# Bucketed self-attention and ternary gated feed-forward block with layernorm residuals

A Trainium2 kernel in Tile, and a series of changes to it. Each change is traced through the code, then its result is given.

The kernel handles 16 batches of 512 rows. A main loop of 1024 iterations takes one 128-row score tile of one head each: `scores` forms a bf16 three-part product on the TensorEngine, `coeff` builds the bucket factor, and `logits` multiplies the two into an `l` tile of `lpool` and keeps row maxima in an `mx` tile. The rest of each batch's computation (`prep`, `softmax`, `residual`, `ffn`, `finish`) is written as Python generators, which `Threads.run` advances once per iteration by priority, slot delays and a matmul credit. Five PSUM banks, `b0` to `b4`, are handed out by name and returned with `th.free`; the scores use three further PSUM slots. Semaphores between writers and readers of a tile are generated, and the order in which the code first writes the tiles of one tag fixes the order in which they take their slots.

## The reference

~~~python
import numpy as np
import jax
import jax.numpy as jnp
def _softmax(x, axis=-1):
    return jax.nn.softmax(x, axis=axis)
def _gelu(x):
    return jax.nn.gelu(x, approximate=True)
def _silu(x):
    return jax.nn.silu(x)
def _sigmoid(x):
    return jax.nn.sigmoid(x)
def _layernorm(x, axis=-1, eps=1e-05):
    m = jnp.mean(x, axis=axis, keepdims=True)
    v = jnp.var(x, axis=axis, keepdims=True)
    return (x - m) / jnp.sqrt(v + eps)
def _scatter_add(tgt, idx, src, axis=0):
    return tgt.at[idx].add(src)
def _segment_sum(src, seg, n):
    return jax.ops.segment_sum(src, seg, n)
kernel_name = 'mk_sandwich_d1_jaxref_r8_681cf9'
def setup_inputs(seed: int=0):
    np.random.seed(seed)
    _w = jnp.asarray
    def _L0_attn_setup():
        import jax, jax.numpy as jnp
        import numpy as np
        H = 16
        NB = 64
        NH = 6
        key = jax.random.key(seed)
        k = jax.random.split(key, 6)
        E = 128
        B, S = (2, 256)
        return {'x': jax.random.normal(k[0], (B, S, E), jnp.float32), 'Wq': jax.random.normal(k[1], (E, E), jnp.float32) * E ** (-0.5), 'bq': jax.random.normal(k[2], (E,), jnp.float32) * 0.02, 'Wv': jax.random.normal(k[3], (E, E), jnp.float32) * E ** (-0.5), 'bv': jax.random.normal(k[4], (E,), jnp.float32) * 0.02, 'hyperplanes': jax.random.normal(k[5], (E // H + 1, NH), jnp.float32)}
    _L0_attn_in = _L0_attn_setup()
    def _L0_ffn_setup():
        import jax, jax.numpy as jnp
        import numpy as np
        D_IN, D_HID = (128, 512)
        def _ternary(key, shape):
            return jax.random.randint(key, shape, -1, 2).astype(jnp.float32)
        def _tlin(x, w, s):
            return jnp.einsum('bsi,oi->bso', x, w) * s
        key = jax.random.key(seed)
        ks = jax.random.split(key, 12)
        inv = lambda fan: 1.0 / np.sqrt(fan).astype(np.float32)
        return {'x': jax.random.normal(ks[0], (4, 256, D_IN), dtype=jnp.float32), 'w1_w': _ternary(ks[1], (D_HID, D_IN)), 'w1_s': jax.random.uniform(ks[2], (D_HID,), dtype=jnp.float32) * inv(D_IN), 'w2_w': _ternary(ks[3], (D_HID, D_IN)), 'w2_s': jax.random.uniform(ks[4], (D_HID,), dtype=jnp.float32) * inv(D_IN), 'h1_w': _ternary(ks[5], (D_HID, D_HID)), 'h1_s': jax.random.uniform(ks[6], (D_HID,), dtype=jnp.float32) * inv(D_HID), 'h2_w': _ternary(ks[7], (D_HID, D_HID)), 'h2_s': jax.random.uniform(ks[8], (D_HID,), dtype=jnp.float32) * inv(D_HID), 'w3_w': _ternary(ks[9], (D_IN, D_HID)), 'w3_s': jax.random.uniform(ks[10], (D_IN,), dtype=jnp.float32) * inv(D_HID)}
    _L0_ffn_in = _L0_ffn_setup()
    _d = {'L0_attn_x': _L0_attn_in['x'], 'L0_attn_Wq': _L0_attn_in['Wq'], 'L0_attn_bq': _L0_attn_in['bq'], 'L0_attn_Wv': _L0_attn_in['Wv'], 'L0_attn_bv': _L0_attn_in['bv'], 'L0_attn_hyperplanes': _L0_attn_in['hyperplanes'], 'L0_ffn_w1_w': _L0_ffn_in['w1_w'], 'L0_ffn_w1_s': _L0_ffn_in['w1_s'], 'L0_ffn_w2_w': _L0_ffn_in['w2_w'], 'L0_ffn_w2_s': _L0_ffn_in['w2_s'], 'L0_ffn_h1_w': _L0_ffn_in['h1_w'], 'L0_ffn_h1_s': _L0_ffn_in['h1_s'], 'L0_ffn_h2_w': _L0_ffn_in['h2_w'], 'L0_ffn_h2_s': _L0_ffn_in['h2_s'], 'L0_ffn_w3_w': _L0_ffn_in['w3_w'], 'L0_ffn_w3_s': _L0_ffn_in['w3_s']}
    _x0 = _d['L0_attn_x']
    _d['L0_attn_x'] = jax.random.normal(jax.random.fold_in(jax.random.key(seed), 1), (16, 512, 128), dtype=_x0.dtype)
    del _x0
    return _d
def reference(L0_attn_x, L0_attn_Wq, L0_attn_bq, L0_attn_Wv, L0_attn_bv, L0_attn_hyperplanes, L0_ffn_w1_w, L0_ffn_w1_s, L0_ffn_w2_w, L0_ffn_w2_s, L0_ffn_h1_w, L0_ffn_h1_s, L0_ffn_h2_w, L0_ffn_h2_s, L0_ffn_w3_w, L0_ffn_w3_s):
    def _L0_attn_ref(x, Wq, bq, Wv, bv, hyperplanes):
        import jax, jax.numpy as jnp
        import numpy as np
        H = 16
        NB = 64
        NH = 6
        B, S, E = x.shape
        Dh = E // H
        q = (x @ Wq.T + bq).reshape(B, S, H, Dh)
        v = (x @ Wv.T + bv).reshape(B, S, H, Dh)
        qa = jnp.concatenate([q, jnp.ones((B, S, H, 1), q.dtype)], axis=-1)
        proj = jnp.einsum('bshe,en->bshn', qa, hyperplanes)
        bits = (proj >= 0).astype(jnp.int32)
        buckets = jnp.einsum('bshn,n->bsh', bits, 2 ** jnp.arange(NH, dtype=jnp.int32))
        b_hs = buckets.transpose(0, 2, 1)
        q = q.transpose(0, 2, 1, 3)
        v = v.transpose(0, 2, 1, 3)
        scores = jnp.einsum('bhsd,bhtd->bhst', q, q) / jnp.sqrt(jnp.float32(E))
        same = (b_hs[:, :, :, None] == b_hs[:, :, None, :]).astype(scores.dtype)
        coeff = NB - 2 + same
        attn = jax.nn.softmax(scores * coeff, axis=-1)
        out = jnp.einsum('bhst,bhtd->bhsd', attn, v)
        return out.transpose(0, 2, 1, 3).reshape(B, S, E)
    def _L0_ffn_ref(x, w1_w, w1_s, w2_w, w2_s, h1_w, h1_s, h2_w, h2_s, w3_w, w3_s):
        import jax, jax.numpy as jnp
        import numpy as np
        D_IN, D_HID = (128, 512)
        def _ternary(key, shape):
            return jax.random.randint(key, shape, -1, 2).astype(jnp.float32)
        def _tlin(x, w, s):
            return jnp.einsum('bsi,oi->bso', x, w) * s
        h = jax.nn.silu(_tlin(x, w1_w, w1_s)) * _tlin(x, w2_w, w2_s)
        h = jax.nn.gelu(_tlin(h, h1_w, h1_s), approximate=False)
        h = jax.nn.gelu(_tlin(h, h2_w, h2_s), approximate=False)
        return _tlin(h, w3_w, w3_s)
    x = L0_attn_x
    x = x + _layernorm(_L0_attn_ref(_layernorm(x, axis=-1), L0_attn_Wq, L0_attn_bq, L0_attn_Wv, L0_attn_bv, L0_attn_hyperplanes), axis=-1)
    x = x + _layernorm(_L0_ffn_ref(_layernorm(x, axis=-1), L0_ffn_w1_w, L0_ffn_w1_s, L0_ffn_w2_w, L0_ffn_w2_s, L0_ffn_h1_w, L0_ffn_h1_s, L0_ffn_h2_w, L0_ffn_h2_s, L0_ffn_w3_w, L0_ffn_w3_s), axis=-1)
    return x
_drawn_inputs = setup_inputs
def setup_inputs(seed=0):
    import zlib
    import numpy as np
    out = dict(_drawn_inputs(seed))
    spreads = {}
    factors = {'L0_attn_bv': 3.199}
    for name, (base, spread) in spreads.items():
        noise = np.random.default_rng([zlib.crc32(name.encode()), seed]).standard_normal(out[name].shape)
        drawn = base * np.exp(spread * noise) if base else spread * noise
        out[name] = jnp.asarray(drawn.astype(out[name].dtype))
    for name, factor in factors.items():
        out[name] = (out[name] * factor).astype(out[name].dtype)
    return out
~~~

## The kernel

This version passes the check below.

~~~python
import math
from contextlib import ExitStack
import concourse.bass as bass
import concourse.tile as tile
from concourse import mybir
from concourse.bass import ts
from concourse.masks import make_identity
from concourse._compat import with_exitstack
F32 = mybir.dt.float32
BF16 = mybir.dt.bfloat16
AF = mybir.ActivationFunctionType
ALU = mybir.AluOpType
AX = mybir.AxisListType
PSUM = bass.MemoryType.PSUM
DRAM = bass.MemoryType.DRAM
P = 128
EPS = 1e-5
NBKT = 64
class Threads:
    def __init__(self, banks):
        self.banks = list(banks)
        self.all = []
        self.slot = 0
        self.credit = 0.0
    def spawn(self, gen, prio):
        self.all.append([prio, len(self.all), gen, None, None])
        self.all.sort(key=lambda t: (t[0], t[1]))
    def free(self, name):
        assert name not in self.banks
        self.banks.append(name)
    def _step(self, t, value=None):
        try:
            t[3] = t[2].send(value)
        except StopIteration:
            self.all.remove(t)
            return False
        if isinstance(t[3], (int, float)):
            t[3] = ("at", self.slot + t[3])
        return True
    def run(self, credit, cap=1.2):
        self.credit = min(self.credit + credit, cap if credit < 100 else credit)
        for t in list(self.all):
            alive = True
            while alive:
                want = t[3]
                if want is None:
                    alive = self._step(t)
                elif callable(want):
                    if not want():
                        break
                    alive = self._step(t)
                elif want[0] == "at":
                    if self.slot < want[1]:
                        break
                    alive = self._step(t)
                else:
                    if self.credit <= 0 or (want[0] == "bank" and not self.banks):
                        break
                    self.credit -= want[1]
                    alive = self._step(
                        t, self.banks.pop(0) if want[0] == "bank" else None
                    )
        self.slot += 1
@with_exitstack
def tile_lsh_attention_ffn(
    ctx: ExitStack,
    tc: tile.TileContext,
    x: bass.AP,
    wq_t: bass.AP,
    bq: bass.AP,
    wv_t: bass.AP,
    bv: bass.AP,
    hyper: bass.AP,
    w1_t: bass.AP,
    w1_s: bass.AP,
    w2_t: bass.AP,
    w2_s: bass.AP,
    h1_t: bass.AP,
    h1_s: bass.AP,
    h2_t: bass.AP,
    h2_s: bass.AP,
    w3_t: bass.AP,
    w3_s: bass.AP,
    out: bass.AP,
):
    nc = tc.nc
    B, S, E = x.shape
    NH = hyper.shape[1]
    DH = hyper.shape[0] - 1
    H = E // DH
    HID = w1_t.shape[1]
    NT = S // P
    NC = HID // P
    GH = 4
    NG = H // GH
    Q = P // GH
    DA = DH + 1
    NP = 3
    KS = NP * NP * DH
    BR, BC, BP = 3, 172, 174
    SCALE = 1.0 / math.sqrt(E)
    PAIR = 2
    SLOTS = H * NT
    N = B * SLOTS
    const = ctx.enter_context(tc.tile_pool(name="const", bufs=1))
    p1 = ctx.enter_context(tc.tile_pool(name="p1", bufs=1))
    p2 = ctx.enter_context(tc.tile_pool(name="p2", bufs=2))
    lpool = ctx.enter_context(tc.tile_pool(name="lpool", bufs=8))
    ps_s = ctx.enter_context(tc.tile_pool(name="ps_s", bufs=3, space=PSUM))
    ps_b = ctx.enter_context(tc.tile_pool(name="ps_b", bufs=1, space=PSUM))
    dram = ctx.enter_context(tc.tile_pool(name="dram", bufs=2, space=DRAM))
    th = Threads(["b0", "b1", "b2", "b3", "b4"])
    def bank(tag, name):
        return ps_b.tile([P, 512], F32, tag=tag, name=name)
    def load_x(b, what):
        xt = p2.tile([P, NT, E], F32, tag=f"xt{what}", name=f"xt{what}_{b}", bufs=1)
        nc.sync.dma_start(out=xt, in_=x[b].rearrange("(p t) e -> p t e", t=NT))
        return xt
    xt0 = load_x(0, "a")
    wq_sb = const.tile([E, E], F32, name="wq_sb")
    nc.scalar.dma_start(out=wq_sb, in_=wq_t)
    wv_sb = const.tile([E, E], F32, name="wv_sb")
    nc.scalar.dma_start(out=wv_sb, in_=wv_t)
    bv_sb = const.tile([P, E], F32, name="bv_sb")
    nc.scalar.dma_start(out=bv_sb, in_=bv.partition_broadcast(P))
    bq_sb = const.tile([E, 1], F32, name="bq_sb")
    nc.sync.dma_start(out=bq_sb, in_=bq.unsqueeze(1), allow_slow_non_contiguous=True)
    hp_sb = const.tile([E, H, NH], F32, name="hp_sb")
    nc.vector.memset(hp_sb, 0.0)
    hb_sb = const.tile([H * NH, 1], F32, name="hb_sb")
    for h in range(H):
        nc.sync.dma_start(
            out=hp_sb[h * DH : (h + 1) * DH, h, :], in_=hyper[0:DH, :]
        )
        nc.sync.dma_start(
            out=hb_sb[h * NH : (h + 1) * NH, :],
            in_=hyper[DH].unsqueeze(1),
            allow_slow_non_contiguous=True,
        )
    ident = const.tile([P, P], F32, name="ident")
    make_identity(nc, ident)
    mhalf = const.tile([P, NT], F32, name="mhalf")
    nc.gpsimd.memset(mhalf, -0.5)
    eps = const.tile([P, 1], F32, name="eps")
    nc.gpsimd.memset(eps, EPS)
    pwf = const.tile([H * NH, H], F32, name="pwf")
    nc.vector.memset(pwf, 0.0)
    idh = ident[0 : H * NH, 0 : H * NH].rearrange("r (h n) -> r h n", n=NH)
    for n in range(NH):
        nc.vector.scalar_tensor_tensor(
            pwf, idh[:, :, n], float(2**n), pwf, op0=ALU.mult, op1=ALU.add
        )
    pw = const.tile([H * NH, H], BF16, name="pw")
    nc.vector.tensor_copy(pw, pwf)
    halves = const.tile([P, PAIR, DA], F32, name="halves")
    for k in range(PAIR):
        nc.vector.tensor_tensor(
            halves[:, k, :],
            ident[:, 2 * k * Q : 2 * k * Q + DA],
            ident[:, (2 * k + 1) * Q : (2 * k + 1) * Q + DA],
            op=ALU.add,
        )
    halves = halves.rearrange("p k d -> p (k d)")
    VC = (H - 1) * DA + Q
    vaugs = []
    for i in range(2):
        va = const.tile([P, NT, VC], F32, name=f"vaug{i}")
        nc.vector.memset(va, 0.0)
        nc.vector.memset(
            va[:, :, 0 : H * DA].rearrange("p t (h d) -> p t h d", d=DA)[:, :, :, DH], 1.0
        )
        vaugs.append(va)
    bkts = []
    for i in range(2):
        bk = const.tile([H, BR, BP], BF16, name=f"bkt{i}")
        nc.vector.memset(bk, 0.0)
        bkts.append(bk)
    w_sb = {}
    def load_ffn():
        def load_w(src, nk, n, name):
            t = const.tile([P, nk, n], F32, name=name)
            nc.sync.dma_start(out=t, in_=src.rearrange("(c p) o -> p c o", p=P))
            w_sb[name] = t
        def load_s(src, name):
            t = const.tile([P, NC], F32, name=name)
            nc.sync.dma_start(
                out=t, in_=src.rearrange("(c p) -> p c", p=P), allow_slow_non_contiguous=True
            )
            w_sb[name] = t
        load_w(w1_t, 1, HID, "w1")
        load_w(w2_t, 1, HID, "w2")
        load_s(w1_s, "w1s")
        load_s(w2_s, "w2s")
        load_w(h1_t, NC, HID, "h1")
        load_s(h1_s, "h1s")
        load_w(h2_t, NC, HID, "h2")
        load_s(h2_s, "h2s")
        load_w(w3_t, NC, E, "w3")
        t = const.tile([P, E], F32, name="w3s")
        nc.sync.dma_start(out=t, in_=w3_s.partition_broadcast(P))
        w_sb["w3s"] = t
    def norm(src, dst, hold, name):
        q = "r" if name[0] in "of" else name[0]
        st = p2.tile([P, NT, nc.vector.BN_STATS_DIM], F32, tag=f"st{q}", name=f"st_{name}")
        mv = hold[:, 0 : NT * nc.vector.BN_AGGR_DIM].rearrange("p (t m) -> p t m", t=NT)
        for t in range(NT):
            nc.vector.bn_stats(st[:, t, :], src[:, t, :])
            if t % 2:
                yield 1
        for t in range(NT):
            nc.vector.bn_aggr(mv[:, t, :], st[:, t, :])
        yield 1
        ve = p2.tile([P, NT], F32, tag=f"ve{q}", name=f"ve_{name}")
        rs = p2.tile([P, NT], F32, tag=f"rs{q}", name=f"rs_{name}")
        nm = p2.tile([P, NT], F32, tag=f"nm{q}", name=f"nm_{name}")
        nc.scalar.activation(ve, mv[:, :, 1], AF.Identity, bias=eps)
        nc.gpsimd.tensor_tensor(rs, ve, mhalf, op=ALU.pow)
        yield 5
        for t in range(NT):
            nc.vector.tensor_scalar(
                nm[:, t : t + 1],
                mv[:, t, 0:1],
                rs[:, t : t + 1],
                -1.0,
                op0=ALU.mult,
                op1=ALU.mult,
            )
        yield 1
        for t in range(NT):
            nc.scalar.activation(
                dst(t),
                src[:, t, :],
                AF.Identity,
                bias=nm[:, t : t + 1],
                scale=rs[:, t : t + 1],
            )
            if t == 1:
                yield 1
        yield 1
    def norm_transposed(src, name):
        xn = p1.tile([P, NT, E], F32, tag=f"xn{name[0]}", name=f"xn_{name}")
        k = yield ("bank", 0.0)
        tp = bank(k, f"tp_{name}")
        yield from norm(src, lambda t: xn[:, t, :], tp, name)
        yield ("pe", 0.7)
        for t in range(NT):
            nc.tensor.transpose(tp[:, ts(t, P)], xn[:, t, :], ident)
        yield 1
        xnt = p2.tile([P, S], F32, tag=f"xnt{name[0]}", name=f"xnt_{name}", bufs=1)
        nc.scalar.copy(xnt, tp)
        th.free(k)
        yield 1
        return xnt
    qds, bkds, bjs = {}, {}, {}
    done = {"av": -1, "x1": -1, "ffn": -1, "prep": -1}
    def prep(b, xt):
        xnt = yield from norm_transposed(xt, f"a{b}")
        k = yield ("bank", 0.87)
        qp = bank(k, f"qp_{b}")
        nc.tensor.matmul(qp, lhsT=wq_sb, rhs=xnt, start=True, stop=True)
        yield 1
        qs = p1.tile([E, S], F32, tag="qs", name=f"qs_{b}")
        nc.scalar.activation(qs, qp, AF.Identity, bias=bq_sb)
        qparts = [
            p1.tile([E, S], BF16, tag=f"q{i}", name=f"q{i}_{b}") for i in range(NP)
        ]
        nc.scalar.activation(qparts[0], qp, AF.Identity, bias=bq_sb)
        yield 1
        nc.vector.scalar_tensor_tensor(
            qp, qp, bq_sb, qparts[0], op0=ALU.add, op1=ALU.subtract
        )
        kp = yield ("bank", 0.87)
        pp = bank(kp, f"pp_{b}")
        nc.tensor.matmul(
            pp[0 : H * NH, :],
            lhsT=hp_sb.rearrange("e h n -> e (h n)"),
            rhs=qs,
            start=True,
            stop=True,
        )
        nc.scalar.copy(qparts[1], qp)
        yield 1
        bits = p1.tile([H * NH, S], BF16, tag="bits", name=f"bits_{b}")
        nc.vector.tensor_scalar(
            bits, pp[0 : H * NH, :], hb_sb, 0.0, op0=ALU.add, op1=ALU.is_ge
        )
        th.free(kp)
        yield 1
        nc.vector.tensor_tensor(qparts[2], qp, qparts[1], op=ALU.subtract)
        th.free(k)
        qd = dram.tile([NP, E, S], BF16, tag="qd", name=f"qd_{b}")
        for i in range(NP):
            nc.sync.dma_start(out=qd[i], in_=qparts[i])
        qds[b] = qd
        k = yield ("bank", 0.4)
        kp = yield ("bank", 0.4)
        bjp = bank(k, f"bjp_{b}")
        for t in range(NT):
            nc.tensor.matmul(
                bjp[:, ts(t, H)], lhsT=bits[:, ts(t, P)], rhs=pw, start=True, stop=True
            )
        bkp = bank(kp, f"bkp_{b}")
        nc.tensor.matmul(bkp[0:H, :], lhsT=pw, rhs=bits, start=True, stop=True)
        yield 1
        bj = p2.tile([P, NT * H], F32, tag="bj", name=f"bj_{b}")
        nc.vector.tensor_copy(bj, bjp[:, 0 : NT * H])
        bjs[b] = bj
        th.free(k)
        bk = bkts[b % 2]
        nc.scalar.copy(
            bk[:, 0 : BR - 1, 0:BC],
            bkp[0:H, 0 : (BR - 1) * BC].rearrange("h (r c) -> h r c", c=BC),
        )
        nc.scalar.copy(bk[:, BR - 1, 0 : S - (BR - 1) * BC], bkp[0:H, (BR - 1) * BC : S])
        th.free(kp)
        bkd = dram.tile([H, BR * BP], BF16, tag="bkd", name=f"bkd_{b}")
        nc.sync.dma_start(out=bkd, in_=bk.rearrange("h r c -> h (r c)"))
        bkds[b] = bkd
        done["prep"] = b
        yield lambda: done["av"] >= b - 2
        k = yield ("bank", 0.87)
        vp = bank(k, f"vp_{b}")
        for t in range(NT):
            nc.tensor.matmul(
                vp[:, ts(t, E)], lhsT=xnt[:, ts(t, P)], rhs=wv_sb, start=True, stop=True
            )
        yield 1
        nc.vector.tensor_tensor(
            vaugs[b % 2][:, :, 0 : H * DA].rearrange("p t (h d) -> p t h d", d=DA)[
                :, :, :, 0:DH
            ],
            vp.rearrange("p (t h d) -> p t h d", t=NT, d=DH),
            bv_sb.rearrange("p (h d) -> p h d", d=DH)
            .unsqueeze(1)
            .to_broadcast([P, NT, H, DH]),
            op=ALU.add,
        )
        th.free(k)
    groups = {}
    def gather(b, g):
        n = f"{b}_{g}"
        ql = p2.tile([KS, GH, S], BF16, tag="ql", name=f"ql_{n}")
        qr = p2.tile([KS, GH, S], BF16, tag="qr", name=f"qr_{n}")
        bb = p2.tile([P, GH, BR * BP], BF16, tag="bb", name=f"bb_{n}")
        src = qds[b][:, g * GH * DH : (g + 1) * GH * DH, :].rearrange(
            "i (k d) s -> i d k s", d=DH
        )
        for i in range(NP):
            for j in range(NP):
                r0 = (i * NP + j) * DH
                nc.sync.dma_start(out=ql[r0 : r0 + DH], in_=src[i])
                nc.sync.dma_start(out=qr[r0 : r0 + DH], in_=src[j])
        nc.sync.dma_start(
            out=bb,
            in_=bkds[b][g * GH : (g + 1) * GH, :].partition_broadcast(P),
        )
        groups[b, g] = (ql, qr, bb)
    sps, cos, ls, mxs = {}, {}, {}, {}
    def where(i):
        j, t = divmod(i, NT)
        b, h = divmod(j, H)
        return b, h, t
    def scores(i):
        b, h, t = where(i)
        ql, qr, _ = groups[b, h // GH]
        k = h % GH
        sp = ps_s.tile([P, S], F32, tag="sp", name=f"sp_{i}")
        nc.tensor.matmul(
            sp, lhsT=ql[:, k, ts(t, P)], rhs=qr[:, k, :], start=True, stop=True
        )
        sps[i] = sp
    def coeff(i):
        b, h, t = where(i)
        bb = groups[b, h // GH][2]
        c = t * H + h
        co = p2.tile([P, BR * BC], BF16, tag="co", name=f"co_{i}", bufs=4)
        nc.vector.tensor_scalar(
            co,
            bb[:, h % GH, :].rearrange("p (r c) -> p r c", c=BP)[:, :, 0:BC],
            bjs[b][:, c : c + 1],
            float(NBKT - 2),
            op0=ALU.is_equal,
            op1=ALU.add,
        )
        cos[i] = co
    def logits(i):
        j, t = divmod(i, NT)
        if t == 0:
            assert len(ls) < 8
            ls[j] = lpool.tile([P, NT, S], F32, tag="l", name=f"l_{j}")
        if i % (PAIR * NT) == 0:
            mxs[j // PAIR] = p2.tile(
                [P, PAIR * NT], F32, tag="mx", name=f"mx_{j // PAIR}", bufs=3
            )
        r = i % (PAIR * NT)
        nc.vector.tensor_tensor_reduce(
            out=ls[j][:, t, :],
            in0=cos.pop(i)[:, 0:S],
            in1=sps.pop(i),
            scale=1.0,
            scalar=-3.0e38,
            op0=ALU.mult,
            op1=ALU.max,
            accum_out=mxs[j // PAIR][:, r : r + 1],
        )
    exps = [0]
    def softmax(m):
        NR = PAIR * NT
        yield 1
        k = yield ("bank", 0.1)
        mp = bank(k, f"mp_{m}")
        nc.tensor.transpose(mp[0:NR, 0:P], mxs.pop(m), ident)
        mr = p2.tile([NR, P], F32, tag="mr", name=f"mr_{m}")
        nc.scalar.copy(mr, mp[0:NR, 0:P])
        th.free(k)
        md = dram.tile([NR, P], F32, tag="md", name=f"md_{m}")
        nc.sync.dma_start(out=md, in_=mr)
        mb = p2.tile([P, PAIR, S], F32, tag="mb", name=f"mb_{m}", bufs=3)
        nc.sync.dma_start(
            out=mb.rearrange("p k s -> p (k s)"),
            in_=md.rearrange("r p -> (r p)").partition_broadcast(P),
        )
        yield 5
        for k in range(PAIR):
            j = m * PAIR + k
            nc.gpsimd.tensor_tensor(
                ls[j],
                ls[j],
                mb[:, k : k + 1, :].to_broadcast([P, NT, S]),
                op=ALU.subtract,
            )
            if k:
                nc.scalar.activation(ls[j - 1], ls[j - 1], AF.Exp, scale=SCALE)
            yield 5
        nc.scalar.activation(ls[j], ls[j], AF.Exp, scale=SCALE)
        yield 2
        b, h0 = divmod(m * PAIR, H)
        va = vaugs[b % 2]
        for u in range(2):
            if u == 0:
                kb = yield ("bank", 0.9)
                av = bank(kb, f"av_{m}")
            else:
                yield ("pe", 0.9)
            for k in range(PAIR):
                c = (h0 + k) * DA
                for t in (2 * u, 2 * u + 1):
                    q0 = (k * 2 + t % 2) * Q
                    nc.tensor.matmul(
                        av[q0 : q0 + Q, :],
                        lhsT=va[:, t, c : c + Q],
                        rhs=ls[m * PAIR + k][:, t, :],
                        start=(u == 0),
                        stop=(u == 1),
                    )
        for k in range(PAIR):
            ls.pop(m * PAIR + k)
        if h0 == H - PAIR:
            done["av"] = b
        yield 1
        avs = p2.tile([P, S], F32, tag="avs", name=f"avs_{m}", bufs=3)
        nc.scalar.copy(avs, av)
        th.free(kb)
        avss[m] = avs
        if m % 2:
            yield 1
            yield from attend_out(m // 2)
    avss = {}
    o_tiles = {}
    def attend_out(gg):
        b, g = divmod(gg, NG)
        n = f"{b}_{g}"
        kb = yield ("bank", 0.7)
        op = bank(kb, f"op_{n}")
        ov = op[:, 0 : NT * GH * DA].rearrange("p (t c) -> p t c", t=NT)
        for i in range(2):
            avs = avss.pop(gg * 2 + i)
            for t in range(NT):
                nc.tensor.matmul(
                    ov[:, t, ts(i, PAIR * DA)],
                    lhsT=avs[:, ts(t, P)],
                    rhs=halves,
                    start=True,
                    stop=True,
                )
        yield 1
        if g == 0:
            o_tiles[b] = p2.tile([P, NT, E], F32, tag="o", name=f"o_{b}")
        ov = ov.rearrange("p t (k d) -> p t k d", d=DA)
        rd = p2.tile([P, NT, GH], F32, tag="rd", name=f"rd_{n}")
        nc.vector.reciprocal(rd, ov[:, :, :, DH])
        nc.vector.tensor_tensor(
            o_tiles[b].rearrange("p t (g k d) -> p t g k d", g=NG, k=GH)[:, :, g],
            ov[:, :, :, 0:DH],
            rd.unsqueeze(3).to_broadcast([P, NT, GH, DH]),
            op=ALU.mult,
        )
        th.free(kb)
        if g == NG - 1:
            th.spawn(residual(b), 0)
    def residual(b):
        o = o_tiles.pop(b)
        xt = load_x(b, "r")
        kb = yield ("bank", 0.0)
        yb = bank(kb, f"yb_{b}")
        ybt = yb.rearrange("p (t e) -> p t e", t=NT)
        yield from norm(o, lambda t: ybt[:, t, :], yb, f"o{b}")
        x1 = p2.tile([P, NT, E], F32, tag="x1", name=f"x1_{b}")
        nc.vector.tensor_tensor(x1, ybt, xt, op=ALU.add)
        th.free(kb)
        yield 1
        xnt = yield from norm_transposed(x1, f"f{b}")
        th.spawn(ffn(b, x1, xnt), 2)
    def ffn(b, x1, xnt):
        yield lambda: done["ffn"] >= b - 1
        h = p2.tile([P, NC, S], F32, tag="h", name=f"h_{b}_0")
        def gate(c, which):
            kb = yield ("bank", 0.87)
            gp = bank(kb, f"{which}_{b}_{c}")
            nc.tensor.matmul(
                gp, lhsT=w_sb[which][:, 0, ts(c, P)], rhs=xnt, start=True, stop=True
            )
            return kb, gp
        for c0 in range(0, NC, 2):
            g1 = []
            for c in (c0, c0 + 1):
                g1.append((yield from gate(c, "w1")))
            g2 = yield from gate(c0, "w2")
            acts = []
            for c, (kb, gp) in zip((c0, c0 + 1), g1):
                a = p2.tile([P, S], F32, tag="a", name=f"a_{b}_{c}")
                nc.scalar.activation(a, gp, AF.Silu, scale=w_sb["w1s"][:, c : c + 1])
                th.free(kb)
                acts.append(a)
            for c, a in zip((c0, c0 + 1), acts):
                if c > c0:
                    g2 = yield from gate(c, "w2")
                yield 1
                kb, gp = g2
                nc.vector.scalar_tensor_tensor(
                    h[:, c, :], gp, w_sb["w2s"][:, c : c + 1], a, op0=ALU.mult, op1=ALU.mult
                )
                th.free(kb)
        for layer in (1, 2):
            w, s = w_sb[f"h{layer}"], w_sb[f"h{layer}s"]
            hin = h
            h = p2.tile([P, NC, S], F32, tag="h", name=f"h_{b}_{layer}")
            for c0 in range(0, NC, 2):
                got = []
                for c in (c0, c0 + 1):
                    kb = yield ("bank", 0.87)
                    hp = bank(kb, f"hp_{b}_{layer}_{c}")
                    for i in range(NC):
                        if i:
                            yield ("pe", 0.87)
                        nc.tensor.matmul(
                            hp,
                            lhsT=w[:, i, ts(c, P)],
                            rhs=hin[:, i, :],
                            start=(i == 0),
                            stop=(i == NC - 1),
                        )
                    got.append((kb, hp))
                for c, (kb, hp) in zip((c0, c0 + 1), got):
                    nc.scalar.activation(h[:, c, :], hp, AF.Gelu, scale=s[:, c : c + 1])
                    th.free(kb)
        kb = yield ("bank", 0.9)
        yp = bank(kb, f"yp_{b}")
        for t in range(NT):
            if t:
                yield ("pe", 0.9)
            for i in range(NC):
                nc.tensor.matmul(
                    yp[:, ts(t, E)],
                    lhsT=h[:, i, ts(t, P)],
                    rhs=w_sb["w3"][:, i, :],
                    start=(i == 0),
                    stop=(i == NC - 1),
                )
        done["ffn"] = b
        yield 1
        th.spawn(finish(b, x1, kb, yp), 0)
    def finish(b, x1, kb, yp):
        y = p1.tile([P, NT, E], F32, tag="y", name=f"y_{b}")
        nc.vector.tensor_tensor(
            y,
            yp.rearrange("p (t e) -> p t e", t=NT),
            w_sb["w3s"].unsqueeze(1).to_broadcast([P, NT, E]),
            op=ALU.mult,
        )
        th.free(kb)
        yield 1
        kb = yield ("bank", 0.0)
        yb = bank(kb, f"yn_{b}")
        ybt = yb.rearrange("p (t e) -> p t e", t=NT)
        yield from norm(y, lambda t: ybt[:, t, :], yb, f"y{b}")
        z = p1.tile([P, NT, E], F32, tag="z", name=f"z_{b}")
        nc.vector.tensor_tensor(z, ybt, x1, op=ALU.add)
        th.free(kb)
        nc.sync.dma_start(out=out[b].rearrange("(p t) e -> p t e", t=NT), in_=z)
    AHEAD = 2
    CREDIT = 1.0
    with tc.manual_schedule():
        th.spawn(prep(0, xt0), 1)
        while done["prep"] < 0:
            th.run(100.0)
        gather(0, 0)
        load_ffn()
        th.run(100.0)
        for i in range(AHEAD):
            scores(i)
        coeff(0)
        for i in range(N):
            b, r = divmod(i, SLOTS)
            if r == 0 and b + 1 < B:
                th.spawn(prep(b + 1, load_x(b + 1, "a")), 1)
            if i % (GH * NT) == 0 and i + GH * NT < N:
                nb, nr = divmod(i + GH * NT, SLOTS)
                assert done["prep"] >= nb
                gather(nb, nr // (GH * NT))
            if i and i % (PAIR * NT) == 0:
                th.spawn(softmax(i // (PAIR * NT) - 1), 0)
            if i + AHEAD < N:
                scores(i + AHEAD)
            if i + 1 < N:
                coeff(i + 1)
            logits(i)
            th.run(CREDIT)
        th.spawn(softmax(N // (PAIR * NT) - 1), 0)
        while th.all:
            th.run(4.0, 4.0)
_INS = [
    ("L0_attn_x", False),
    ("L0_attn_Wq", True),
    ("L0_attn_bq", False),
    ("L0_attn_Wv", True),
    ("L0_attn_bv", False),
    ("L0_attn_hyperplanes", False),
    ("L0_ffn_w1_w", True),
    ("L0_ffn_w1_s", False),
    ("L0_ffn_w2_w", True),
    ("L0_ffn_w2_s", False),
    ("L0_ffn_h1_w", True),
    ("L0_ffn_h1_s", False),
    ("L0_ffn_h2_w", True),
    ("L0_ffn_h2_s", False),
    ("L0_ffn_w3_w", True),
    ("L0_ffn_w3_s", False),
]
_OUT = ((16, 512, 128), "float32")
def kernel(**inputs):
    import numpy as _np
    import concourse.bacc as _bacc
    import concourse.tile as _tile
    from concourse import mybir as _mybir
    from concourse.bass_utils import run_bass_kernel_spmd as _run
    nc = _bacc.Bacc("TRN2", target_bir_lowering=False, num_devices=1)
    arrays, args = {}, []
    for name, turned in _INS:
        a = _np.asarray(inputs[name])
        a = _np.ascontiguousarray(a.T if turned else a)
        arrays[f"in_{name}_dram"] = a
        args.append(
            nc.dram_tensor(
                f"in_{name}_dram", a.shape, _mybir.dt.from_np(a.dtype), kind="ExternalInput"
            ).ap()
        )
    shape, dtype = _OUT
    args.append(
        nc.dram_tensor(
            "out_0_dram", shape, _mybir.dt.from_np(_np.dtype(dtype)), kind="ExternalOutput"
        ).ap()
    )
    with _tile.TileContext(nc) as tc:
        tile_lsh_attention_ffn(tc, *args)
    r = _run(nc, [arrays], core_ids=[0])
    return r.results[0]["out_0_dram"]
~~~

## The check

Each version is built for the chip and then run in the instruction-level simulator with its race detector on. The run must end, and the outputs must be finite and agree with the reference within bounds. A version can fail by a data race (a PSUM bank conflict among them), a semaphore race, a deadlock, NaN or inf, wrong values, a read of memory that it has not written, or a refusal by the build. The simulator fills memory that was never written with NaN and refuses most reads of bytes that still belong to an earlier tile. Tile gives a tile its slot at its first write; tiles of one tag take their slots in the order in which the code first writes them, while other ready work may be reordered; a deadlock over slots is found when the kernel is built.

## Change 1, to the kernel above

~~~diff
--- before.py
+++ after.py
@@ -183,7 +183,7 @@
             w_sb[name] = t
         def load_s(src, name):
             t = const.tile([P, NC], F32, name=name)
-            nc.sync.dma_start(
+            nc.scalar.dma_start(
                 out=t, in_=src.rearrange("(c p) -> p c", p=P), allow_slow_non_contiguous=True
             )
             w_sb[name] = t
@@ -197,7 +197,7 @@
         load_s(h2_s, "h2s")
         load_w(w3_t, NC, E, "w3")
         t = const.tile([P, E], F32, name="w3s")
-        nc.sync.dma_start(out=t, in_=w3_s.partition_broadcast(P))
+        nc.scalar.dma_start(out=t, in_=w3_s.partition_broadcast(P))
         w_sb["w3s"] = t
     def norm(src, dst, hold, name):
         q = "r" if name[0] in "of" else name[0]
@@ -386,7 +386,7 @@
     def logits(i):
         j, t = divmod(i, NT)
         if t == 0:
-            assert len(ls) < 8
+            assert len(ls) < 8, (i, sorted(ls), th.banks, [(t[0], t[3]) for t in th.all])
             ls[j] = lpool.tile([P, NT, S], F32, tag="l", name=f"l_{j}")
         if i % (PAIR * NT) == 0:
             mxs[j // PAIR] = p2.tile(
~~~

The change issues the `load_s` loads and the `w3s` broadcast load from `nc.scalar` instead of `nc.sync`, and adds a message to the `len(ls) < 8` assert in `logits`. Two things are to be checked: whether every reader of the scale tiles and `w3s` in `ffn` and `finish` waits for those loads, and whether `logits` uses its own `t` after the assert's comprehension over `th.all`.

`load_ffn` writes `w1s`, `w2s`, `h1s`, `h2s` and `w3s` with one DMA each. Their readers are the Silu and Gelu activations on the ScalarEngine, and the `scalar_tensor_tensor` with `w2s` and the `tensor_tensor` with `w3s` on the VectorEngine. By the Trainium skill's page "DMA: Bandwidth & Descriptors", only the full semaphore count shows that a transfer has landed, so an activation queued behind the DMA on `nc.scalar` also needs a wait. The generated dependency from a tile's write to each reader supplies it, whichever engine issues. The same page lets ACT issue plain copies; all five are F32 to F32. A scale load has 128 × 4 one-element runs, 32 on each of 16 engines, far below 65,535.

In `logits`, `t` comes from `divmod(i, NT)`. A Python 3 comprehension binds its own `t` in its own scope, so `ls[j][:, t, :]` keeps the row tile. The message is evaluated only when the condition is false, and its entries `t[0]` and `t[3]` exist in every five-element thread record.

Verdict: it passes the check.

Result: the version passed the check.

## Change 2, to the kernel above

~~~diff
--- before.py
+++ after.py
@@ -386,7 +386,7 @@
     def logits(i):
         j, t = divmod(i, NT)
         if t == 0:
-            assert len(ls) < 8
+            assert len(ls) < 8, (i, sorted(ls), th.banks, [(t[0], t[3]) for t in th.all])
             ls[j] = lpool.tile([P, NT, S], F32, tag="l", name=f"l_{j}")
         if i % (PAIR * NT) == 0:
             mxs[j // PAIR] = p2.tile(
@@ -434,59 +434,44 @@
             yield 5
         nc.scalar.activation(ls[j], ls[j], AF.Exp, scale=SCALE)
         yield 2
-        b, h0 = divmod(m * PAIR, H)
+        if m % 2:
+            yield from attend(m // 2)
+    o_tiles = {}
+    def attend(gg):
+        b, g = divmod(gg, NG)
+        n = f"{b}_{g}"
         va = vaugs[b % 2]
-        for u in range(2):
-            if u == 0:
-                kb = yield ("bank", 0.9)
-                av = bank(kb, f"av_{m}")
-            else:
+        kb = yield ("bank", 0.9)
+        av = bank(kb, f"av_{n}")
+        for t in range(NT):
+            if t:
                 yield ("pe", 0.9)
-            for k in range(PAIR):
-                c = (h0 + k) * DA
-                for t in (2 * u, 2 * u + 1):
-                    q0 = (k * 2 + t % 2) * Q
-                    nc.tensor.matmul(
-                        av[q0 : q0 + Q, :],
-                        lhsT=va[:, t, c : c + Q],
-                        rhs=ls[m * PAIR + k][:, t, :],
-                        start=(u == 0),
-                        stop=(u == 1),
-                    )
-        for k in range(PAIR):
-            ls.pop(m * PAIR + k)
-        if h0 == H - PAIR:
+            for k in range(GH):
+                c = (g * GH + k) * DA
+                nc.tensor.matmul(
+                    av[k * Q : (k + 1) * Q, :],
+                    lhsT=va[:, t, c : c + Q],
+                    rhs=ls[gg * GH + k][:, t, :],
+                    start=(t == 0),
+                    stop=(t == NT - 1),
+                )
+        for k in range(GH):
+            ls.pop(gg * GH + k)
+        if g == NG - 1:
             done["av"] = b
         yield 1
-        avs = p2.tile([P, S], F32, tag="avs", name=f"avs_{m}", bufs=3)
+        avs = p1.tile([P, S], F32, tag="avs", name=f"avs_{n}")
         nc.scalar.copy(avs, av)
         th.free(kb)
-        avss[m] = avs
-        if m % 2:
-            yield 1
-            yield from attend_out(m // 2)
-    avss = {}
-    o_tiles = {}
-    def attend_out(gg):
-        b, g = divmod(gg, NG)
-        n = f"{b}_{g}"
+        yield 1
         kb = yield ("bank", 0.7)
         op = bank(kb, f"op_{n}")
-        ov = op[:, 0 : NT * GH * DA].rearrange("p (t c) -> p t c", t=NT)
-        for i in range(2):
-            avs = avss.pop(gg * 2 + i)
-            for t in range(NT):
-                nc.tensor.matmul(
-                    ov[:, t, ts(i, PAIR * DA)],
-                    lhsT=avs[:, ts(t, P)],
-                    rhs=halves,
-                    start=True,
-                    stop=True,
-                )
+        for t in range(NT):
+            nc.tensor.transpose(op[:, ts(t, P)], avs[:, ts(t, P)], ident)
         yield 1
         if g == 0:
             o_tiles[b] = p2.tile([P, NT, E], F32, tag="o", name=f"o_{b}")
-        ov = ov.rearrange("p t (k d) -> p t k d", d=DA)
+        ov = op.rearrange("p (t k q) -> p t k q", t=NT, k=GH)
         rd = p2.tile([P, NT, GH], F32, tag="rd", name=f"rd_{n}")
         nc.vector.reciprocal(rd, ov[:, :, :, DH])
         nc.vector.tensor_tensor(
~~~

The change replaces the per-pair products in `softmax` with one four-head `attend` per group, transposes its result with `ident`, uses one `avs` buffer, and adds an assert message. Two things are to be checked: whether `ls` holds fewer than eight heads whenever `logits` opens another, and whether the transposed `op`, viewed as `p t k q`, holds each head's values and denominator where `rd` and `o_tiles` read them.

`logits(i)` opens head j at `i` = 4j. The only removal from `ls` is now `ls.pop(gg * GH + k)` in `attend`, which `softmax` reaches only `if m % 2`, so heads 0 to 3 leave together through `softmax(1)`. The loop spawns that thread at `i` = 16. Its yields of 1, 5, 5, 5 and 2 resume it in the runs of iterations 17, 22, 27, 32 and 34 even when bank and credit are granted at once. `attend(0)` therefore cannot pop before iteration 34. At `i` = 32, `t` is 0 and j is 8, and `ls` still holds heads 0 to 7. Eight is not below eight, so `assert len(ls) < 8` fails while the kernel is being built.

The view of `op` is consistent. Head k fills partitions 32k to 32k+31 of `av`, with values in rows 0 to 7 and the ones column's sum in row 8. After the transpose with `ident` these are `q` 0 to 7 and `q` = `DH`, which `o_tiles` and `rd` read.

Verdict: the build refuses it.

Result: the version was refused by the build.

~~~text
AssertionError: (32, [0, 1, 2, 3, 4, 5, 6, 7], ['b3', 'b1', 'b2', 'b4', 'b0'], [(0, ('at', 52)), (0, ('at', 55)), (0, None)])
  line 660, in kernel: tile_lsh_attention_ffn(tc, *args)
  line 612, in tile_lsh_attention_ffn: logits(i)
  line 389, in logits: assert len(ls) < 8, (i, sorted(ls), th.banks, [(t[0], t[3]) for t in th.all])
~~~

## Change 3, to the kernel above

This one passes the check and is taken as given; later changes start from it.

~~~diff
--- before.py
+++ after.py
@@ -386,7 +386,7 @@
     def logits(i):
         j, t = divmod(i, NT)
         if t == 0:
-            assert len(ls) < 8
+            assert len(ls) < 8, (i, sorted(ls), th.banks, [(t[0], t[3]) for t in th.all])
             ls[j] = lpool.tile([P, NT, S], F32, tag="l", name=f"l_{j}")
         if i % (PAIR * NT) == 0:
             mxs[j // PAIR] = p2.tile(
~~~

## Change 4, on top of change 3

~~~diff
--- before.py
+++ after.py
@@ -105,7 +105,7 @@
     const = ctx.enter_context(tc.tile_pool(name="const", bufs=1))
     p1 = ctx.enter_context(tc.tile_pool(name="p1", bufs=1))
     p2 = ctx.enter_context(tc.tile_pool(name="p2", bufs=2))
-    lpool = ctx.enter_context(tc.tile_pool(name="lpool", bufs=8))
+    lpool = ctx.enter_context(tc.tile_pool(name="lpool", bufs=10))
     ps_s = ctx.enter_context(tc.tile_pool(name="ps_s", bufs=3, space=PSUM))
     ps_b = ctx.enter_context(tc.tile_pool(name="ps_b", bufs=1, space=PSUM))
     dram = ctx.enter_context(tc.tile_pool(name="dram", bufs=2, space=DRAM))
~~~

The change raises the `bufs` of `lpool`, which holds the `l` tiles of logits, from 8 to 10. Two things are to be checked: whether all the SBUF pools together fit the usable bytes of a partition with ten `l` slots, and whether the `len(ls) < 8` assert and the first-write order of the `l` tiles agree with the slots that `lpool` provides.

An `l` tile is `[P, NT, S]` in F32, 4 × 512 × 4 = 8 KiB per partition, so `lpool` with `bufs=10` asks for 80 KiB. The Trainium skill's page "SBUF — State Buffer" gives 224 − 16 = 208 KiB usable, which leaves 128 KiB for the other pools.

`const` takes over 32 KiB: `h1` and `h2` 16, `w1`, `w2` and `w3` 6, the `vaug` pair 5.2, the `bkt` pair 2, five 512-byte tiles and `hp_sb`. `p1` takes 14: `xna`, `xnf`, `qs`, `y` and `z` at 2 each, four bf16 tiles at 1. `p2` takes over 83: `ql` and `qr` 16, `h` 16, `mb` 12, `bb` 8.1, `avs` 6, `co` 4, the four single-slot `xt` and `xnt` tiles 8, `o`, `x1` and `a` 12, `mr` and `bj` 1.5. That exceeds 129 KiB, so the total passes 209 and `lpool` cannot be placed.

The assert still limits `ls` to eight open heads, written in ascending j, which ten slots would cover. The build stops at the pool itself.

Verdict: the build refuses it.

Result: the version was refused by the build.

~~~text
ValueError: Not enough space for pool "lpool" with 80 kb per partition, max_allocated=0 in MemoryType.SB. There was 76.0625 kb per partition left
  Pool allocated at kernel.py:108
  line 675, in kernel: tile_lsh_attention_ffn(tc, *args)
~~~
